# A change to a kernel

A Trainium2 kernel in Tile. Each change is traced through the code before it is run; then its result is given, and at the end why.

## The inputs

From the reference program:

~~~python
kernel_name = 'mk_cond_resid_d2_seqx_r2_6e4bb0'
_drawn_inputs = setup_inputs
def setup_inputs(seed: int=0):
    np.random.seed(seed)
    _w = jnp.asarray
    def _rec_inputs():
        import jax
        import jax.numpy as jnp
        _rk = jax.random.key(seed)
        x = -1.528e-05 + 0.9999 * jax.random.normal(jax.random.fold_in(_rk, 1), (128, 128, 512), jnp.float32)
        _lenS = 128 - jax.random.randint(jax.random.fold_in(_rk, 7), (128,), 0, max(1, 128 // 4) + 1, jnp.int32)
        _lenS2 = 128 - jax.random.randint(jax.random.fold_in(_rk, 8), (128,), 0, max(1, 128 // 4) + 1, jnp.int32)
        cond_1024 = -0.00608245 + 1.00131 * jax.random.normal(jax.random.fold_in(_rk, 11), (128, 512), jnp.float32)
        return (x, cond_1024)
    x, cond_1024 = _rec_inputs()
    def _L0_cond_setup():
        import jax, jax.numpy as jnp
        import numpy as np
        LATENT = 512
        key = jax.random.key(seed)
        k1, k2, k3, k4 = jax.random.split(key, 4)
        B, T, D = (64, 256, LATENT)
        h_t = jax.random.normal(k1, (B, D), dtype=jnp.float32)
        z = jax.random.normal(k2, (B, T, D), dtype=jnp.float32)
        bound = 1.0 / np.sqrt(2 * D)
        W = jax.random.uniform(k3, (D, 2 * D), minval=-bound, maxval=bound, dtype=jnp.float32)
        b = jax.random.uniform(k4, (D,), minval=-bound, maxval=bound, dtype=jnp.float32)
        alpha = jnp.full((D,), 0.1, dtype=jnp.float32)
        return {'h_t': h_t, 'z': z, 'W': W, 'b': b, 'alpha': alpha}
    _L0_cond_all = _L0_cond_setup()
    _L0_cond_in = {k: v for k, v in _L0_cond_all.items() if k in ('W', 'b', 'alpha')}
    del _L0_cond_all
    def _L1_cond_setup():
        import jax, jax.numpy as jnp
        import numpy as np
        N, T, D, H = (64, 256, 512, 512)
        key = jax.random.key(seed)
        k1, k2, k3, k4 = jax.random.split(key, 4)
        x = jax.random.normal(k1, (N, T, D), dtype=jnp.float32)
        h0 = jax.random.normal(k2, (N, H), dtype=jnp.float32)
        Wx = jax.random.normal(k3, (D, H), dtype=jnp.float32) / jnp.sqrt(jnp.float32(D))
        Wh = jax.random.normal(k4, (H, H), dtype=jnp.float32) / jnp.sqrt(jnp.float32(H))
        b = jnp.zeros((H,), dtype=jnp.float32)
        return {'x': x, 'h0': h0, 'Wx': Wx, 'Wh': Wh, 'b': b}
    _L1_cond_all = _L1_cond_setup()
    _L1_cond_in = {k: v for k, v in _L1_cond_all.items() if k in ('Wx', 'Wh', 'b')}
    del _L1_cond_all
    return {'x': x, 'cond_1024': cond_1024, 'L0_cond_W': _L0_cond_in['W'], 'L0_cond_b': _L0_cond_in['b'], 'L0_cond_alpha': _L0_cond_in['alpha'], 'L1_cond_Wx': _L1_cond_in['Wx'], 'L1_cond_Wh': _L1_cond_in['Wh'], 'L1_cond_b': _L1_cond_in['b']}
def setup_inputs(seed=0):
    import zlib
    import numpy as np
    out = dict(_drawn_inputs(seed))
    spreads = {'L0_cond_alpha': (0.10000000149011612, 0.6), 'L1_cond_b': (0.0, 0.1)}
    factors = {'L0_cond_b': 26.719}
    for name, (base, spread) in spreads.items():
        noise = np.random.default_rng([zlib.crc32(name.encode()), seed]).standard_normal(out[name].shape)
        drawn = base * np.exp(spread * noise) if base else spread * noise
        out[name] = jnp.asarray(drawn.astype(out[name].dtype))
    for name, factor in factors.items():
        out[name] = (out[name] * factor).astype(out[name].dtype)
    return out
~~~

## The kernel

This version passes the check below.

~~~python
from contextlib import ExitStack
import concourse.bass as bass
import concourse.tile as tile
from concourse import mybir
from concourse._compat import with_exitstack
F32 = mybir.dt.float32
AF = mybir.ActivationFunctionType
ALU = mybir.AluOpType
@with_exitstack
def kernel_body(
    ctx: ExitStack,
    tc: tile.TileContext,
    x: bass.AP,
    cond: bass.AP,
    w0: bass.AP,
    b0: bass.AP,
    alpha: bass.AP,
    wx1: bass.AP,
    wh1: bass.AP,
    b1: bass.AP,
    out: bass.AP,
):
    nc = tc.nc
    N, T, D = x.shape
    P = 128
    C = D // P
    Q = 4
    S = 32
    G = 4
    H = G // 2
    NG = T // G
    LAG = 2 * G
    assert N == P and D == Q * C * S and T % G == 0
    const = ctx.enter_context(tc.tile_pool(name="const", bufs=1))
    xpool = ctx.enter_context(tc.tile_pool(name="xpool", bufs=6))
    opool = ctx.enter_context(tc.tile_pool(name="opool", bufs=3))
    tpool = ctx.enter_context(tc.tile_pool(name="tpool", bufs=5))
    spool = ctx.enter_context(tc.tile_pool(name="spool", bufs=1))
    cpool = ctx.enter_context(tc.tile_pool(name="cpool", bufs=2))
    hpool = ctx.enter_context(tc.tile_pool(name="hpool", bufs=2))
    work = ctx.enter_context(tc.tile_pool(name="work", bufs=2))
    psum = ctx.enter_context(tc.tile_pool(name="psum", bufs=1, space=bass.MemoryType.PSUM))
    plan = []
    def at(time, fn, *args):
        plan.append((time, len(plan), fn, args))
    STATE, PRODUCT = 3.57, 1.73
    def share(t):
        g, k = divmod(t, G)
        return (((), (), (), (5, 6)) if g == 0 else ((0, 1), (2, 3), (4, 5), (6,)))[k]
    start, clock = [], 24.3
    for t in range(T + LAG + 4):
        start.append(clock)
        g = t // G
        layers = (t < T) + (t >= LAG)
        groups = (g + 1 < NG) + (1 <= g <= NG)
        busy = STATE * layers + PRODUCT * len(share(t)) * groups + (STATE + 0.6 if t < G - 1 else 0.0)
        clock += max(busy, STATE + (3.0 if t < T else 0.7))
    x_in = {}
    x_view = x.rearrange("(a i) t (q r) -> t q i a r", i=S, q=Q)
    o_view = out.rearrange("(a i) t (q r) -> t q i a r", i=S, q=Q)
    both = (nc.sync, nc.scalar)
    def load_x(t, engines=(nc.sync,)):
        x_in[t] = xpool.tile([P, C, P], F32, tag="x", name=f"x_{t}")
        for q in range(Q):
            engines[q % len(engines)].dma_start(out=x_in[t][q * S : (q + 1) * S], in_=x_view[t, q])
    def store(t, o):
        for q in range(Q):
            engine = both[q % 2] if t == T - 1 else nc.sync
            engine.dma_start(out=o_view[t, q], in_=o[q * S : (q + 1) * S])
    w_in = {}
    def load_w0(h, name):
        view = w0.rearrange("(a i) (h q r) -> h q i a r", i=S, h=2, q=Q)[h]
        tile_ = tpool.tile([P, C, G, P], F32, tag="T", name=f"{name}_in")
        w_in[name] = tile_.rearrange("p a m r -> p (a m) r")
        for q in range(Q):
            both[q % 2].dma_start(out=w_in[name][q * S : (q + 1) * S], in_=view[q])
    def load_w1(w, name):
        view = w.rearrange("(q c j) n -> q j c n", q=Q, c=C)
        tile_ = tpool.tile([P, C, G, P], F32, tag="T", name=f"{name}_in")
        w_in[name] = tile_.rearrange("p c m r -> p c (m r)")
        for q in range(Q):
            nc.sync.dma_start(out=w_in[name][q * S : (q + 1) * S], in_=view[q])
    rows = const.tile([S, 3, S], F32, tag="rows", name="rows")
    turned = const.tile([S, 3, S], F32, tag="turned", name="turned")
    per_feature = const.tile([P, 3, C], F32, tag="per_feature", name="per_feature")
    leak = const.tile([P, C], F32, tag="leak", name="leak")
    cond_in = work.tile([P, C, P], F32, tag="s", name="cond_in")
    condT = const.tile([P, C, P], F32, tag="condT", name="condT")
    def load_small():
        nc.gpsimd.memset(rows, 0.0)
        for i, v in enumerate((b0, alpha, b1)):
            nc.gpsimd.dma_start(
                out=rows[: Q * C, i], in_=v.rearrange("(a j) -> a j", j=S)
            )
        cond_view = cond.rearrange("(a i) (q r) -> q i a r", i=S, q=Q)
        for q in range(Q):
            nc.gpsimd.dma_start(out=cond_in[q * S : (q + 1) * S], in_=cond_view[q])
    def small_vectors():
        nc.vector.transpose(turned, rows)
        for q in range(Q):
            nc.vector.tensor_copy(
                per_feature[q * S : (q + 1) * S], turned[:, :, q * C : (q + 1) * C]
            )
        nc.vector.tensor_scalar(leak, per_feature[:, 1], -1.0, 1.0, ALU.mult, ALU.add)
    def from_natural(dst, src):
        nc.vector.transpose(
            dst.rearrange("p c (a i) -> p c a i", i=S), src.rearrange("p a (c j) -> p c a j", j=S)
        )
    def to_natural(dst, src):
        nc.vector.transpose(
            dst.rearrange("p a (c j) -> p c a j", j=S), src.rearrange("p c (a i) -> p c a i", i=S)
        )
    def transpose_w0(w_T, name, kc):
        nc.vector.transpose(
            w_T[:, kc].rearrange("p m (q i) -> p m q i", i=S),
            w_in[name].rearrange("p (q m) (c j) -> p c m q j", q=Q, j=S)[:, kc],
        )
    def permute_w1(w_P, name, kc):
        nc.scalar.copy(
            w_P[:, kc].rearrange("p m (q j) -> p m q j", q=Q),
            w_in[name][:, kc].rearrange("p (q m j) -> p m q j", q=Q, m=C),
        )
    class Layer:
        def __init__(self, name, bias):
            self.name, self.bias = name, bias
            self.sums, self.kept, self.bank, self.pre, self.state = {}, {}, {}, {}, {}
            self.w = const.tile([P, C, C, P], F32, tag=f"w{name}", name=f"w{name}")
            self.wh = const.tile([P, C, C, P], F32, tag=f"wh{name}", name=f"wh{name}")
            self.right = {1: self.block(0, 0), 2: self.block(1, 0), 3: self.block(1, 1)}
            for i in (4, 5, 6, 7):
                self.right[i] = const.tile([P, 2, 2, P], F32, tag=f"w{name}{i}", name=f"w{name}{i}")
        def block(self, k, n):
            return self.w[:, 2 * k : 2 * k + 2, 2 * n : 2 * n + 2, :]
        def combine_weights(self, i, eng):
            r, b = self.right, self.block
            one, two = {
                5: (b(0, 1), b(0, 0)), 6: (b(1, 1), r[5]), 7: (b(1, 1), b(0, 1)), 4: (b(1, 0), r[6])
            }[i]
            eng.tensor_tensor(r[i], one, two, ALU.subtract)
        def act(self, g, i, k):
            return ring[g][:, 2 * k : 2 * k + 2, H * i : H * i + H, :]
        def add_up(self, g, i):
            n, a, s = self.name, lambda i, k: self.act(g, i, k), self.sums
            s[g, i] = spool.tile([P, 2, H, P], F32, tag=f"s{n}_{i}", name=f"s{n}_{g}_{i}")
            if i == 1:
                nc.gpsimd.tensor_tensor(s[g, i], a(1, 0), a(1, 1), ALU.add)
            else:
                one, two = {
                    2: (s[g, 1], a(0, 0)), 3: (a(0, 0), a(1, 0)), 4: (a(0, 1), s.get((g, 2)))
                }[i]
                nc.gpsimd.tensor_tensor(s[g, i], one, two, ALU.subtract)
        def left(self, g, i):
            if i in (1, 2, 4):
                return self.act(g, *{1: (0, 0), 2: (0, 1), 4: (1, 1)}[i])
            return self.sums[g, {5: 1, 6: 2, 7: 3, 3: 4}[i]]
        def multiply(self, g, i, tag, first):
            if first:
                self.bank[tag] = psum.tile(
                    [P, 2, H * P], F32, tag=f"ps{tag}{self.name}", name=f"ps{tag}{self.name}_{g}_{i}"
                )
            ps, a, w = self.bank[tag], self.left(g, i), self.right[i]
            for m in range(2):
                for c in range(2):
                    nc.tensor.matmul(
                        ps[:, m], w[:, c, m, :], a[:, c],
                        start=first and m == 0 and c == 0, stop=c == 1, skip_group_check=True,
                    )
        def evacuate(self, dst, tag, half):
            for m in range(2):
                f = 2 * half + m
                nc.scalar.activation(
                    dst[:, m].rearrange("p h b -> p (h b)"), self.bank[tag][:, m], AF.Identity,
                    bias=self.bias[:, f : f + 1],
                )
        def keep(self, g, i, tag, half):
            s = spool.tile([P, 2, H, P], F32, tag=f"k{self.name}_{i}", name=f"k{self.name}_{g}_{i}")
            self.evacuate(s, tag, half)
            self.kept[i] = s
        def result(self, g, i, half):
            self.pre[g, i, half] = cpool.tile(
                [P, 2, H, P], F32, tag=f"c{self.name}_{i}{half}", name=f"c{self.name}_{g}_{i}{half}",
                bufs=1 + i,
            )
            return self.pre[g, i, half]
        def add(self, g, i, half, tag, kept):
            flat = lambda s: s.rearrange("p m h b -> p m (h b)")
            nc.vector.tensor_tensor(
                flat(self.result(g, i, half)), self.bank[tag], flat(self.kept[kept]), ALU.add
            )
        def last(self, g):
            self.evacuate(self.result(g, 1, 0), "x", 0)
        def products(self, g, places, time):
            if not 0 <= g < NG:
                return time
            order = (
                (1, "x", True, self.keep, (g, "p1", "x", 0)),
                (5, "v", True, self.keep, (g, "p5", "v", 1)),
                (6, "x", False, self.keep, (g, "u2", "x", 1)),
                (3, "v", False, self.add, (g, 0, 1, "v", "u2")),
                (7, "x", False, self.add, (g, 1, 1, "x", "p5")),
                (2, "v", True, self.add, (g, 0, 0, "v", "p1")),
                (4, "x", False, self.last, (g,)),
            )
            for place in places:
                i, tag, first, fn, args = order[place]
                at(time, self.multiply, g, i, tag, first)
                time += PRODUCT
                at(time + 0.05, fn, *args)
            return time
        def from_inputs(self, t, half):
            g, k = divmod(t, G)
            return self.pre[g, k // H, half][:, :, k % H]
        def state_bank(self, t, half):
            self.state[t, half] = psum.tile(
                [P, 2, P], F32, tag=f"ps{half}{self.name}", name=f"ps{half}{self.name}_{t}"
            )
            return self.state[t, half]
        def seed(self, t, half):
            nc.scalar.copy(self.state_bank(t, half), self.from_inputs(t, half))
        def state_product(self, t, half, h):
            alone = (t, half) not in self.state
            ps = self.state_bank(t, half) if alone else self.state[t, half]
            for m in range(2):
                for c in range(C):
                    nc.tensor.matmul(
                        ps[:, m], self.wh[:, c, 2 * half + m, :], h[t - 1][:, c],
                        start=alone and m == 0 and c == 0, stop=c == C - 1, skip_group_check=True,
                    )
        def input_product(self, t):
            g, k = divmod(t, G)
            ps = [self.state_bank(t, half) for half in range(2)]
            for c in range(C):
                for m in range(C):
                    nc.tensor.matmul(
                        ps[m // 2][:, m % 2], self.w[:, c, m, :], ring[g][:, c, k],
                        start=c == 0 and m % 2 == 0, stop=False, skip_group_check=True,
                    )
    L0, L1 = Layer("a", per_feature[:, 0]), Layer("b", per_feature[:, 2])
    ring = {}
    h0, h1, s0 = {-1: condT}, {-1: condT}, {}
    two = (slice(0, 2), slice(2, 4))
    def prepare_x(t):
        g, k = divmod(t, G)
        if k == 0:
            ring[g] = tpool.tile([P, C, G, P], F32, tag="T", name=f"T_{g}")
        from_natural(ring[g][:, :, k, :], x_in.pop(t))
    def at_of(t):
        g, k = divmod(t, G)
        return ring[g][:, :, k]
    def gate0(t, i):
        if i == 0:
            s0[t] = work.tile([P, C, P], F32, tag="s", name=f"s_{t}")
            h0[t] = hpool.tile([P, C, P], F32, tag="h0", name=f"h0_{t}")
        ps = L0.state.pop((t, i))
        if t < G:
            for m in range(2):
                f = 2 * i + m
                nc.scalar.activation(s0[t][:, f], ps[:, m], AF.Sigmoid, bias=L0.bias[:, f : f + 1])
        else:
            nc.scalar.activation(s0[t][:, two[i]], ps, AF.Sigmoid)
    def mix0(t, i):
        s = s0[t]
        nc.vector.tensor_tensor(s[:, two[i]], s[:, two[i]], at_of(t)[:, two[i]], ALU.mult)
        for m in (2 * i, 2 * i + 1):
            nc.vector.scalar_tensor_tensor(
                s[:, m], h0[t - 1][:, m], leak[:, m : m + 1], s[:, m], ALU.mult, ALU.add
            )
    def tanh0(t, i):
        nc.scalar.activation(h0[t][:, two[i]], s0[t][:, two[i]], AF.Tanh)
    def residual(t, i, h):
        r = at_of(t)[:, two[i]]
        nc.gpsimd.tensor_tensor(r, r, h[t][:, two[i]], ALU.add)
    def tanh1(t, i):
        if i == 0:
            h1[t] = hpool.tile([P, C, P], F32, tag="h1", name=f"h1_{t}")
        ps = L1.state.pop((t, i))
        if t == 0:
            first = work.tile([P, 2, P], F32, tag="first", name=f"first_{i}")
            nc.vector.tensor_tensor(first, ps, L1.from_inputs(t, i), ALU.add)
            ps = first
        nc.scalar.activation(h1[t][:, two[i]], ps, AF.Tanh)
    def finish(t):
        o = opool.tile([P, C, P], F32, tag="o", name=f"o_{t}")
        to_natural(o, at_of(t))
        store(t, o)
    at(0.0, load_small)
    at(0.1, load_w0, 1, "wz")
    at(0.2, load_x, 0, both)
    for n, t in enumerate((4, 5, 6, 7)):
        at(0.3 + 0.01 * n, load_x, t, (both[t % 2],))
    at(0.4, load_w0, 0, "wh0")
    at(0.5, load_x, 1)
    at(9.0, small_vectors)
    at(9.5, prepare_x, 0)
    at(9.51, load_x, 2)
    for kc in range(C):
        at(10.0 + 0.6 * kc, transpose_w0, L0.w, "wz", kc)
    at(11.9, L0.input_product, 0)
    for t, time in ((4, 12.6), (5, 13.3), (6, 14.7), (7, 15.4)):
        at(time, prepare_x, t)
    for i, time in ((5, 14.0), (6, 16.1), (7, 16.8), (4, 17.5)):
        at(time, L0.combine_weights, i, nc.vector)
    for i, time in ((1, 16.2), (2, 17.4), (4, 18.7), (3, 20.0)):
        at(time, L0.add_up, 1, i)
    L0.products(1, (0,), 14.4)
    L0.products(1, (1, 2, 3, 4), 17.4)
    at(18.2, from_natural, condT, cond_in)
    for kc in range(C):
        at(18.9 + 0.6 * kc, transpose_w0, L0.wh, "wh0", kc)
    at(start[0] + 1.0, prepare_x, 1)
    at(start[0] + 1.01, load_x, 3)
    at(start[0] + 1.02, load_w1, wx1, "wx")
    at(start[0] + 1.03, load_w1, wh1, "wh1")
    at(start[1] + 1.0, prepare_x, 2)
    at(start[2] + 1.0, prepare_x, 3)
    for kc in range(C):
        at(start[2] + 6.0 + 1.5 * kc, permute_w1, L1.w, "wx", kc)
        at(start[5] + 5.0 + 1.5 * kc, permute_w1, L1.wh, "wh1", kc)
    for n, i in enumerate((5, 6, 7, 4)):
        at(start[3] + 4.5 + 1.3 * n, L1.combine_weights, i, nc.gpsimd)
    for t in range(T + LAG):
        g, k = divmod(t, G)
        now = start[t]
        if t + 3 * G < T + G and t + 2 * G < T:
            at(now + 0.01, load_x, t + 2 * G)
        if t < T:
            for i in range(2):
                end = now + STATE * (1 + i) / 2
                at(now + STATE * i / 2, L0.state_product, t, i, h0)
                at(end + 0.05, gate0, t, i)
                at(end + 0.5, mix0, t, i)
                at(end + 1.75, tanh0, t, i)
                if t + 1 >= G and t + 1 < T:
                    due = start[G] - 1.5 + 0.4 * i if t == G - 1 else end + 2.2
                    at(due, L0.seed, t + 1, i)
                at(end + 2.3, residual, t, i, h0)
            now += STATE
        if t < G - 1:
            at(now + 0.6, L0.input_product, t + 1)
            now += STATE
        u = t - LAG
        if u >= 0:
            for i in range(2):
                end = now + STATE * (1 + i) / 2
                at(now + STATE * i / 2, L1.state_product, u, i, h1)
                at(end + 0.05, tanh1, u, i)
                if u + 1 < T:
                    at(end + 0.5, L1.seed, u + 1, i)
                at(end + 0.6, residual, u, i, h1)
            at(end + 1.4, finish, u)
            now += STATE
        now = L0.products(g + 1, share(t), now)
        now = L1.products(g - 1, share(t), now)
        if t < G:
            at((start[2] + 1.1, start[3] + 0.5, start[3] + 1.2, start[3] + 4.5)[t], prepare_x, t + LAG)
        elif t + LAG < T:
            at(0.45 * start[t] + 0.55 * start[t + 1], prepare_x, t + LAG)
        if k == G - 1:
            a, b, c = start[t + 1], start[t + 2], start[t + 3]
            for i, due0, due1 in (
                (1, a - 0.25 * (a - start[t]), max(a - 0.12 * (a - start[t]), start[t] + STATE + 2.4)),
                (2, a + 0.07 * (b - a), a + 0.2 * (b - a)),
                (4, a + 0.55 * (b - a), a + 0.65 * (b - a)),
                (3, b + 0.45 * (c - b), b + 0.55 * (c - b)),
            ):
                if g + 2 < NG:
                    at(due0, L0.add_up, g + 2, i)
                if g < NG:
                    at(due1, L1.add_up, g, i)
    with tc.manual_schedule():
        for _, _, fn, args in sorted(plan, key=lambda p: p[:2]):
            fn(*args)
_INS = [
    "x", "cond_1024", "L0_cond_W", "L0_cond_b", "L0_cond_alpha",
    "L1_cond_Wx", "L1_cond_Wh", "L1_cond_b",
]
_OUTS = [((128, 128, 512), "float32")]
def kernel(**inputs):
    import numpy as _np
    import concourse.bacc as _bacc
    import concourse.tile as _tile
    from concourse import mybir as _mybir
    from concourse.bass_utils import run_bass_kernel_spmd as _run
    nc = _bacc.Bacc("TRN2", target_bir_lowering=False, num_devices=1)
    arrays, args = {}, []
    for name in _INS:
        a = _np.ascontiguousarray(inputs[name])
        arrays[f"in_{name}_dram"] = a
        args.append(nc.dram_tensor(f"in_{name}_dram", a.shape, _mybir.dt.from_np(a.dtype), kind="ExternalInput").ap())
    for i, (shape, dtype) in enumerate(_OUTS):
        dt = _mybir.dt.from_np(_np.dtype(dtype))
        args.append(nc.dram_tensor(f"out_{i}_dram", shape, dt, kind="ExternalOutput").ap())
    with _tile.TileContext(nc) as tc:
        kernel_body(tc, *args)
    r = _run(nc, [arrays], core_ids=[0])
    got = tuple(r.results[0][f"out_{i}_dram"] for i in range(len(_OUTS)))
    return got[0]
~~~

## The check

Each version is built for the chip and then run in the instruction-level simulator with its race detector on. The run must end, and the outputs must be finite and agree with the reference within bounds. A version can fail by a data race, a semaphore race, a deadlock, NaN or inf, wrong values, a read of memory that it has not written, or a refusal by the build. The simulator fills memory that was never written with NaN and refuses most reads of bytes that still belong to an earlier tile. Tile gives a tile its slot at its first write; tiles of one tag take their slots in the order in which the code first writes them, while other ready work may be reordered; a deadlock over slots is found when the kernel is built. The race detector takes semaphore waits and drains, with what follows from them, as order. Queue order serves between TensorE's matmuls and transposes, except in the row-tile case below; on another engine it does not order a compute instruction's write after an earlier compute instruction's read, whatever the distance. It also counts as data races, when nothing orders them, two engines on one PSUM bank and 32-partition quadrant, reads included; two matmuls from different row tiles of one tiling mode into one bank and quadrant; and two Pool instructions in which different Q7 cores both read or both write the same 16 partitions, the cores being counted from each operand's start partition. A wait on an engine's compute instruction covers its earlier compute instructions. Most reads of SBUF or PSUM bytes last written under another tensor's name are refused, padding included.

## Change 1, to the kernel above

~~~diff
--- before.py
+++ after.py
@@ -29,31 +29,39 @@
     G = 4
     H = G // 2
     NG = T // G
-    LAG = 2 * G
+    AHEAD = 2 * G
+    LAG = 2 * G + 1
     assert N == P and D == Q * C * S and T % G == 0
     const = ctx.enter_context(tc.tile_pool(name="const", bufs=1))
-    xpool = ctx.enter_context(tc.tile_pool(name="xpool", bufs=6))
+    xpool = ctx.enter_context(tc.tile_pool(name="xpool", bufs=5))
     opool = ctx.enter_context(tc.tile_pool(name="opool", bufs=3))
     tpool = ctx.enter_context(tc.tile_pool(name="tpool", bufs=5))
     spool = ctx.enter_context(tc.tile_pool(name="spool", bufs=1))
-    cpool = ctx.enter_context(tc.tile_pool(name="cpool", bufs=2))
+    cpool = ctx.enter_context(tc.tile_pool(name="cpool", bufs=1))
     hpool = ctx.enter_context(tc.tile_pool(name="hpool", bufs=2))
     work = ctx.enter_context(tc.tile_pool(name="work", bufs=2))
     psum = ctx.enter_context(tc.tile_pool(name="psum", bufs=1, space=bass.MemoryType.PSUM))
     plan = []
     def at(time, fn, *args):
         plan.append((time, len(plan), fn, args))
-    STATE, PRODUCT = 3.57, 1.73
-    def share(t):
+    STATE, PRODUCT, DEEP = 3.57, 1.73, 1.56
+    OUTER = 1, 5, 6, 3, 7, 2, 4
+    def shares(t):
         g, k = divmod(t, G)
-        return (((), (), (), (5, 6)) if g == 0 else ((0, 1), (2, 3), (4, 5), (6,)))[k]
+        if t < 5:
+            return {3: [(0, 1, OUTER[5:6])], 4: [(0, 1, OUTER[6:])]}.get(t, [])
+        said = (
+            [(1, g - 2, OUTER[4:])], [(0, g + 1, OUTER[:4])],
+            [(0, g + 1, OUTER[4:])], [(1, g - 1, OUTER[:4])],
+        )[k]
+        return [x for x in said if 0 <= x[1] < NG]
     start, clock = [], 24.3
     for t in range(T + LAG + 4):
         start.append(clock)
-        g = t // G
         layers = (t < T) + (t >= LAG)
-        groups = (g + 1 < NG) + (1 <= g <= NG)
-        busy = STATE * layers + PRODUCT * len(share(t)) * groups + (STATE + 0.6 if t < G - 1 else 0.0)
+        busy = STATE * layers + (STATE + 0.6 if t < G - 1 else 0.0)
+        for layer, g, which in shares(t):
+            busy += (DEEP if layer == 0 and g > 1 else PRODUCT) * len(which)
         clock += max(busy, STATE + (3.0 if t < T else 0.7))
     x_in = {}
     x_view = x.rearrange("(a i) t (q r) -> t q i a r", i=S, q=Q)
@@ -120,45 +128,59 @@
             w_P[:, kc].rearrange("p m (q j) -> p m q j", q=Q),
             w_in[name][:, kc].rearrange("p (q m j) -> p m q j", q=Q, m=C),
         )
+    PAIRS = {
+        "left": {1: (0, 0), 2: (0, 1), 4: (1, 1)}, "right": {1: (0, 0), 2: (1, 0), 3: (1, 1)},
+    }
+    SUM = {5: 0, 6: 1, 7: 2, 3: 3}
+    COMBINATION = {5: 0, 6: 1, 7: 2, 4: 3}
+    def sums(eng, out, a, which):
+        one, two, op = {
+            5: (lambda: a(1, 0), lambda: a(1, 1), ALU.add),
+            6: (lambda: out(0), lambda: a(0, 0), ALU.subtract),
+            7: (lambda: a(0, 0), lambda: a(1, 0), ALU.subtract),
+            3: (lambda: a(0, 1), lambda: out(1), ALU.subtract),
+        }[which]
+        eng.tensor_tensor(out(SUM[which]), one(), two(), op)
+    def combinations(eng, out, b, which):
+        one, two = {
+            5: (lambda: b(0, 1), lambda: b(0, 0)),
+            6: (lambda: b(1, 1), lambda: out(0)),
+            7: (lambda: b(1, 1), lambda: b(0, 1)),
+            4: (lambda: b(1, 0), lambda: out(1)),
+        }[which]
+        eng.tensor_tensor(out(COMBINATION[which]), one(), two(), ALU.subtract)
+    banks = {}
+    def bank(tag, name):
+        banks[tag] = psum.tile([P, 4, P], F32, tag=tag, name=f"{tag}_{name}")
     class Layer:
-        def __init__(self, name, bias):
-            self.name, self.bias = name, bias
-            self.sums, self.kept, self.bank, self.pre, self.state = {}, {}, {}, {}, {}
+        X, V, V2 = "B0", "B1", "A1"
+        def __init__(self, name):
+            self.name = name
+            self.S, self.kept, self.pre, self.state = {}, {}, {}, {}
             self.w = const.tile([P, C, C, P], F32, tag=f"w{name}", name=f"w{name}")
             self.wh = const.tile([P, C, C, P], F32, tag=f"wh{name}", name=f"wh{name}")
-            self.right = {1: self.block(0, 0), 2: self.block(1, 0), 3: self.block(1, 1)}
-            for i in (4, 5, 6, 7):
-                self.right[i] = const.tile([P, 2, 2, P], F32, tag=f"w{name}{i}", name=f"w{name}{i}")
+            self.wc = const.tile([P, 4, 2, 2, P], F32, tag=f"wc{name}", name=f"wc{name}")
         def block(self, k, n):
             return self.w[:, 2 * k : 2 * k + 2, 2 * n : 2 * n + 2, :]
-        def combine_weights(self, i, eng):
-            r, b = self.right, self.block
-            one, two = {
-                5: (b(0, 1), b(0, 0)), 6: (b(1, 1), r[5]), 7: (b(1, 1), b(0, 1)), 4: (b(1, 0), r[6])
-            }[i]
-            eng.tensor_tensor(r[i], one, two, ALU.subtract)
+        def combine_weights(self, which, eng):
+            combinations(eng, lambda j: self.wc[:, j], self.block, which)
         def act(self, g, i, k):
             return ring[g][:, 2 * k : 2 * k + 2, H * i : H * i + H, :]
-        def add_up(self, g, i):
-            n, a, s = self.name, lambda i, k: self.act(g, i, k), self.sums
-            s[g, i] = spool.tile([P, 2, H, P], F32, tag=f"s{n}_{i}", name=f"s{n}_{g}_{i}")
-            if i == 1:
-                nc.gpsimd.tensor_tensor(s[g, i], a(1, 0), a(1, 1), ALU.add)
-            else:
-                one, two = {
-                    2: (s[g, 1], a(0, 0)), 3: (a(0, 0), a(1, 0)), 4: (a(0, 1), s.get((g, 2)))
-                }[i]
-                nc.gpsimd.tensor_tensor(s[g, i], one, two, ALU.subtract)
+        def add_up(self, g, which):
+            if which == 5:
+                self.S[g] = spool.tile(
+                    [P, 4, 2, H, P], F32, tag=f"s{self.name}", name=f"s{self.name}_{g}"
+                )
+            sums(nc.gpsimd, lambda j: self.S[g][:, j], lambda i, k: self.act(g, i, k), which)
         def left(self, g, i):
-            if i in (1, 2, 4):
-                return self.act(g, *{1: (0, 0), 2: (0, 1), 4: (1, 1)}[i])
-            return self.sums[g, {5: 1, 6: 2, 7: 3, 3: 4}[i]]
+            return self.S[g][:, SUM[i]] if i in SUM else self.act(g, *PAIRS["left"][i])
+        def right(self, i):
+            return self.wc[:, COMBINATION[i]] if i in COMBINATION else self.block(*PAIRS["right"][i])
         def multiply(self, g, i, tag, first):
             if first:
-                self.bank[tag] = psum.tile(
-                    [P, 2, H * P], F32, tag=f"ps{tag}{self.name}", name=f"ps{tag}{self.name}_{g}_{i}"
-                )
-            ps, a, w = self.bank[tag], self.left(g, i), self.right[i]
+                bank(tag, f"{self.name}_{g}_{i}")
+            ps = banks[tag].rearrange("p (m h) b -> p m (h b)", m=2)
+            a, w = self.left(g, i), self.right(i)
             for m in range(2):
                 for c in range(2):
                     nc.tensor.matmul(
@@ -169,50 +191,45 @@
             for m in range(2):
                 f = 2 * half + m
                 nc.scalar.activation(
-                    dst[:, m].rearrange("p h b -> p (h b)"), self.bank[tag][:, m], AF.Identity,
-                    bias=self.bias[:, f : f + 1],
+                    dst[:, 2 * m : 2 * m + 2], banks[tag][:, 2 * m : 2 * m + 2], AF.Identity,
+                    bias=per_feature[:, 2, f : f + 1],
                 )
         def keep(self, g, i, tag, half):
-            s = spool.tile([P, 2, H, P], F32, tag=f"k{self.name}_{i}", name=f"k{self.name}_{g}_{i}")
+            s = spool.tile([P, 4, P], F32, tag=f"k{self.name}_{i}", name=f"k{self.name}_{g}_{i}")
             self.evacuate(s, tag, half)
             self.kept[i] = s
         def result(self, g, i, half):
             self.pre[g, i, half] = cpool.tile(
-                [P, 2, H, P], F32, tag=f"c{self.name}_{i}{half}", name=f"c{self.name}_{g}_{i}{half}",
-                bufs=1 + i,
+                [P, 4, P], F32, tag=f"c{self.name}_{i}{half}", name=f"c{self.name}_{g}_{i}{half}"
             )
             return self.pre[g, i, half]
         def add(self, g, i, half, tag, kept):
-            flat = lambda s: s.rearrange("p m h b -> p m (h b)")
-            nc.vector.tensor_tensor(
-                flat(self.result(g, i, half)), self.bank[tag], flat(self.kept[kept]), ALU.add
-            )
-        def last(self, g):
-            self.evacuate(self.result(g, 1, 0), "x", 0)
-        def products(self, g, places, time):
-            if not 0 <= g < NG:
-                return time
-            order = (
-                (1, "x", True, self.keep, (g, "p1", "x", 0)),
-                (5, "v", True, self.keep, (g, "p5", "v", 1)),
-                (6, "x", False, self.keep, (g, "u2", "x", 1)),
-                (3, "v", False, self.add, (g, 0, 1, "v", "u2")),
-                (7, "x", False, self.add, (g, 1, 1, "x", "p5")),
-                (2, "v", True, self.add, (g, 0, 0, "v", "p1")),
-                (4, "x", False, self.last, (g,)),
-            )
-            for place in places:
-                i, tag, first, fn, args = order[place]
+            nc.vector.tensor_tensor(self.result(g, i, half), banks[tag], self.kept[kept], ALU.add)
+        def last(self, g, tag):
+            self.evacuate(self.result(g, 1, 0), tag, 0)
+        def products(self, g, which, time):
+            X, V, V2 = self.X, self.V, self.V2
+            plan_of = {
+                1: (X, True, self.keep, (g, "p1", X, 0)),
+                5: (V, True, self.keep, (g, "p5", V, 1)),
+                6: (X, False, self.keep, (g, "u2", X, 1)),
+                3: (V, False, self.add, (g, 0, 1, V, "u2")),
+                7: (X, False, self.add, (g, 1, 1, X, "p5")),
+                2: (V2, True, self.add, (g, 0, 0, V2, "p1")),
+                4: (X, False, self.last, (g, X)),
+            }
+            for i in which:
+                tag, first, fn, args = plan_of[i]
                 at(time, self.multiply, g, i, tag, first)
                 time += PRODUCT
                 at(time + 0.05, fn, *args)
             return time
         def from_inputs(self, t, half):
             g, k = divmod(t, G)
-            return self.pre[g, k // H, half][:, :, k % H]
+            return self.pre[g, k // H, half][:, k % H :: H]
         def state_bank(self, t, half):
             self.state[t, half] = psum.tile(
-                [P, 2, P], F32, tag=f"ps{half}{self.name}", name=f"ps{half}{self.name}_{t}"
+                [P, 2, P], F32, tag=f"r{half}{self.name}", name=f"r{half}{self.name}_{t}"
             )
             return self.state[t, half]
         def seed(self, t, half):
@@ -226,16 +243,142 @@
                         ps[:, m], self.wh[:, c, 2 * half + m, :], h[t - 1][:, c],
                         start=alone and m == 0 and c == 0, stop=c == C - 1, skip_group_check=True,
                     )
+    INNER = 1, 2, 6, 3, 7, 4, 5
+    class DeepLayer(Layer):
+        X, V, V2 = "A0", "B0", "B0"
+        def __init__(self, name):
+            super().__init__(name)
+            self.wi = const.tile([P, 2, 4, 4, P], F32, tag=f"wi{name}", name=f"wi{name}")
+            self.inner, self.parts = {}, {}
+        def combine_inner(self, kind, which, eng):
+            out = self.wi[:, kind]
+            if kind == 0:
+                w = self.w.rearrange("p (k a) (n b) f -> p a b k n f", a=2, b=2)
+                out = out.rearrange("p (k n) j f -> p j k n f", k=2)
+                combinations(eng, lambda j: out[:, j], lambda a, b: w[:, a, b], which)
+            else:
+                combinations(eng, lambda j: out[:, :, j], lambda a, b: self.wc[:, :, a, b], which)
+        def add_up_inner(self, g, kind, which, eng):
+            if kind == 0 and which == 5:
+                self.inner[g] = spool.tile([P, 2, 4, 4, P], F32, tag="inner", name=f"inner_{g}")
+            out = self.inner[g][:, kind]
+            if kind == 0:
+                x = ring[g].rearrange("p (k a) (i b) n -> p b a i k n", a=2, b=2)
+                out = out.rearrange("p (i k) j n -> p j i k n", i=2)
+                sums(eng, lambda j: out[:, j], lambda b, a: x[:, b, a], which)
+            else:
+                sums(eng, lambda j: out[:, :, j], lambda b, a: self.S[g][:, :, a, b], which)
+        def left_inner(self, g, outer, i):
+            if outer in SUM:
+                if i in SUM:
+                    return self.inner[g][:, 1, SUM[outer], SUM[i]]
+                b, a = PAIRS["left"][i]
+                return self.S[g][:, SUM[outer], a, b]
+            row, col = PAIRS["left"][outer]
+            if i in SUM:
+                return self.inner[g][:, 0, 2 * row + col, SUM[i]]
+            b, a = PAIRS["left"][i]
+            return ring[g][:, 2 * col + a, 2 * row + b]
+        def right_inner(self, outer, i):
+            if outer in COMBINATION:
+                o = COMBINATION[outer]
+                if i in COMBINATION:
+                    return self.wi[:, 1, o, COMBINATION[i]]
+                return self.wc[(slice(None), o) + PAIRS["right"][i]]
+            k, n = PAIRS["right"][outer]
+            if i in COMBINATION:
+                return self.wi[:, 0, 2 * k + n, COMBINATION[i]]
+            a, b = PAIRS["right"][i]
+            return self.w[:, 2 * k + a, 2 * n + b]
+        def multiply_deep(self, g, outer, tag, first):
+            for n, i in enumerate(INNER):
+                part, place = divmod(n, 4)
+                if first and place == 0:
+                    bank(f"{tag}{part}", f"{self.name}_{g}_{outer}")
+                nc.tensor.matmul(
+                    banks[f"{tag}{part}"][:, place], self.right_inner(outer, i),
+                    self.left_inner(g, outer, i),
+                    start=first and place == 0, stop=True, skip_group_check=True,
+                )
+        def halves(self, tag, other):
+            return ((banks[f"{tag}0"], other[:, 0:4]), (banks[f"{tag}1"][:, 0:3], other[:, 4:7]))
+        def keep_deep(self, g, i, tag):
+            self.kept[i] = spool.tile([P, 7, P], F32, tag=f"k{self.name}_{i}", name=f"k{self.name}_{g}_{i}")
+            for ps, s in self.halves(tag, self.kept[i]):
+                nc.scalar.copy(s, ps)
+        def part(self, g, i, half, fresh):
+            if fresh:
+                self.parts[g, i] = cpool.tile(
+                    [P, 2, 7, P], F32, tag=f"c{self.name}_{i}", name=f"c{self.name}_{g}_{i}"
+                )
+            return self.parts[g, i][:, half]
+        def add_deep(self, g, i, half, tag, kept):
+            c = self.part(g, i, half, half == 1)
+            k = self.kept[kept]
+            for (ps, out), (_, s) in zip(self.halves(tag, c), self.halves(tag, k)):
+                nc.vector.tensor_tensor(out, ps, s, ALU.add)
+        def last_deep(self, g, tag):
+            for ps, out in self.halves(tag, self.part(g, 1, 0, False)):
+                nc.scalar.copy(out, ps)
+        def products_deep(self, g, which, time):
+            plan_of = {
+                1: ("A", True, self.keep_deep, (g, "p1", "A")),
+                5: ("B", True, self.keep_deep, (g, "p5", "B")),
+                6: ("A", False, self.keep_deep, (g, "u2", "A")),
+                3: ("B", False, self.add_deep, (g, 0, 1, "B", "u2")),
+                7: ("A", False, self.add_deep, (g, 1, 1, "A", "p5")),
+                2: ("B", True, self.add_deep, (g, 0, 0, "B", "p1")),
+                4: ("A", False, self.last_deep, (g, "A")),
+            }
+            for i in which:
+                tag, first, fn, args = plan_of[i]
+                at(time, self.multiply_deep, g, i, tag, first)
+                time += DEEP
+                at(time + 0.05, fn, *args)
+            return time
+        def evacuate(self, dst, tag, half):
+            nc.scalar.copy(dst, banks[tag])
+        def result(self, g, i, half):
+            return self.part(g, i, half, half == 1)[:, 0:4]
+        def gather(self, t, eng):
+            g, k = divmod(t, G)
+            c = self.parts[g, k // H]
+            if k % H == 0:
+                p1_p5 = c[:, :, 0:7:6]
+                eng.tensor_tensor(c[:, :, 2:4], c[:, :, 2:4], p1_p5, ALU.add)
+            else:
+                eng.tensor_tensor(c[:, :, 4], c[:, :, 4], c[:, :, 2], ALU.add)
+        def bank_of(self, t):
+            self.state[t] = psum.tile([P, 2, 4, P], F32, tag="ra", name=f"ra_{t}")
+            return self.state[t][:, :, 0:2]
+        def seed_deep(self, t):
+            g, k = divmod(t, G)
+            c = self.parts[g, k // H]
+            out = self.bank_of(t)
+            if g == 1:
+                nc.scalar.copy(out, c[:, :, k % H : 4 : H])
+            elif k % H == 0:
+                nc.vector.tensor_tensor(out, c[:, :, 0:3:2], c[:, :, 1:4:2], ALU.add)
+            else:
+                u3 = c[:, :, 4:5].broadcast_to([P, 2, 2, P])
+                nc.vector.tensor_tensor(out, c[:, :, 5:7], u3, ALU.add)
+        def state_product(self, t, half, h):
+            for m in range(2):
+                for c in range(C):
+                    nc.tensor.matmul(
+                        self.state[t][:, half, m], self.wh[:, c, 2 * half + m, :], h[t - 1][:, c],
+                        start=False, stop=c == C - 1, skip_group_check=True,
+                    )
         def input_product(self, t):
             g, k = divmod(t, G)
-            ps = [self.state_bank(t, half) for half in range(2)]
+            ps = self.bank_of(t)
             for c in range(C):
                 for m in range(C):
                     nc.tensor.matmul(
-                        ps[m // 2][:, m % 2], self.w[:, c, m, :], ring[g][:, c, k],
+                        ps[:, m // 2, m % 2], self.w[:, c, m, :], ring[g][:, c, k],
                         start=c == 0 and m % 2 == 0, stop=False, skip_group_check=True,
                     )
-    L0, L1 = Layer("a", per_feature[:, 0]), Layer("b", per_feature[:, 2])
+    L0, L1 = DeepLayer("a"), Layer("b")
     ring = {}
     h0, h1, s0 = {-1: condT}, {-1: condT}, {}
     two = (slice(0, 2), slice(2, 4))
@@ -251,13 +394,11 @@
         if i == 0:
             s0[t] = work.tile([P, C, P], F32, tag="s", name=f"s_{t}")
             h0[t] = hpool.tile([P, C, P], F32, tag="h0", name=f"h0_{t}")
-        ps = L0.state.pop((t, i))
-        if t < G:
-            for m in range(2):
-                f = 2 * i + m
-                nc.scalar.activation(s0[t][:, f], ps[:, m], AF.Sigmoid, bias=L0.bias[:, f : f + 1])
-        else:
-            nc.scalar.activation(s0[t][:, two[i]], ps, AF.Sigmoid)
+        for m in range(2):
+            f = 2 * i + m
+            nc.scalar.activation(
+                s0[t][:, f], L0.state[t][:, i, m], AF.Sigmoid, bias=per_feature[:, 0, f : f + 1]
+            )
     def mix0(t, i):
         s = s0[t]
         nc.vector.tensor_tensor(s[:, two[i]], s[:, two[i]], at_of(t)[:, two[i]], ALU.mult)
@@ -290,7 +431,7 @@
         at(0.3 + 0.01 * n, load_x, t, (both[t % 2],))
     at(0.4, load_w0, 0, "wh0")
     at(0.5, load_x, 1)
-    at(9.0, small_vectors)
+    at(12.5, small_vectors)
     at(9.5, prepare_x, 0)
     at(9.51, load_x, 2)
     for kc in range(C):
@@ -300,10 +441,10 @@
         at(time, prepare_x, t)
     for i, time in ((5, 14.0), (6, 16.1), (7, 16.8), (4, 17.5)):
         at(time, L0.combine_weights, i, nc.vector)
-    for i, time in ((1, 16.2), (2, 17.4), (4, 18.7), (3, 20.0)):
+    for i, time in ((5, 16.2), (6, 17.4), (3, 18.7), (7, 20.0)):
         at(time, L0.add_up, 1, i)
-    L0.products(1, (0,), 14.4)
-    L0.products(1, (1, 2, 3, 4), 17.4)
+    L0.products(1, OUTER[:1], 14.4)
+    L0.products(1, OUTER[1:5], 17.4)
     at(18.2, from_natural, condT, cond_in)
     for kc in range(C):
         at(18.9 + 0.6 * kc, transpose_w0, L0.wh, "wh0", kc)
@@ -314,15 +455,17 @@
     at(start[1] + 1.0, prepare_x, 2)
     at(start[2] + 1.0, prepare_x, 3)
     for kc in range(C):
-        at(start[2] + 6.0 + 1.5 * kc, permute_w1, L1.w, "wx", kc)
-        at(start[5] + 5.0 + 1.5 * kc, permute_w1, L1.wh, "wh1", kc)
+        at(start[3] + 5.0 + 0.5 * kc, permute_w1, L1.w, "wx", kc)
+        at(start[4] + 5.0 + 0.5 * kc, permute_w1, L1.wh, "wh1", kc)
     for n, i in enumerate((5, 6, 7, 4)):
-        at(start[3] + 4.5 + 1.3 * n, L1.combine_weights, i, nc.gpsimd)
+        at(start[1] + 1.3 * n, L0.combine_inner, 0, i, nc.gpsimd)
+        at(start[2] + 1.3 * n, L0.combine_inner, 1, i, nc.gpsimd)
+        at(start[5] + 1.3 * n, L1.combine_weights, i, nc.gpsimd)
     for t in range(T + LAG):
         g, k = divmod(t, G)
         now = start[t]
-        if t + 3 * G < T + G and t + 2 * G < T:
-            at(now + 0.01, load_x, t + 2 * G)
+        if AHEAD <= t + AHEAD < T:
+            at(now + 0.01, load_x, t + AHEAD)
         if t < T:
             for i in range(2):
                 end = now + STATE * (1 + i) / 2
@@ -330,10 +473,11 @@
                 at(end + 0.05, gate0, t, i)
                 at(end + 0.5, mix0, t, i)
                 at(end + 1.75, tanh0, t, i)
-                if t + 1 >= G and t + 1 < T:
-                    due = start[G] - 1.5 + 0.4 * i if t == G - 1 else end + 2.2
-                    at(due, L0.seed, t + 1, i)
                 at(end + 2.3, residual, t, i, h0)
+            if G <= t + 1 < T:
+                if t + 1 >= 2 * G:
+                    at(now + 1.0, L0.gather, t + 1, nc.vector)
+                at(start[G] - 0.9 if t == G - 1 else end + 1.74, L0.seed_deep, t + 1)
             now += STATE
         if t < G - 1:
             at(now + 0.6, L0.input_product, t + 1)
@@ -345,28 +489,34 @@
                 at(now + STATE * i / 2, L1.state_product, u, i, h1)
                 at(end + 0.05, tanh1, u, i)
                 if u + 1 < T:
-                    at(end + 0.5, L1.seed, u + 1, i)
+                    at(end + 0.5 if (u + 1) % G else now + STATE + 2 * PRODUCT + 0.1, L1.seed, u + 1, i)
                 at(end + 0.6, residual, u, i, h1)
             at(end + 1.4, finish, u)
             now += STATE
-        now = L0.products(g + 1, share(t), now)
-        now = L1.products(g - 1, share(t), now)
+        for layer, group, which in shares(t):
+            if layer == 1:
+                now = L1.products(group, which, now)
+            elif group == 1:
+                now = L0.products(group, which, now)
+            else:
+                now = L0.products_deep(group, which, now)
         if t < G:
-            at((start[2] + 1.1, start[3] + 0.5, start[3] + 1.2, start[3] + 4.5)[t], prepare_x, t + LAG)
-        elif t + LAG < T:
-            at(0.45 * start[t] + 0.55 * start[t + 1], prepare_x, t + LAG)
-        if k == G - 1:
-            a, b, c = start[t + 1], start[t + 2], start[t + 3]
-            for i, due0, due1 in (
-                (1, a - 0.25 * (a - start[t]), max(a - 0.12 * (a - start[t]), start[t] + STATE + 2.4)),
-                (2, a + 0.07 * (b - a), a + 0.2 * (b - a)),
-                (4, a + 0.55 * (b - a), a + 0.65 * (b - a)),
-                (3, b + 0.45 * (c - b), b + 0.55 * (c - b)),
-            ):
-                if g + 2 < NG:
-                    at(due0, L0.add_up, g + 2, i)
-                if g < NG:
-                    at(due1, L1.add_up, g, i)
+            at((start[2] + 1.1, start[3] + 0.5, start[3] + 1.2, start[3] + 4.5)[t], prepare_x, t + AHEAD)
+        elif t + AHEAD < T:
+            at(max(start[t] + 2 * STATE + 1.5, 0.3 * start[t] + 0.7 * start[t + 1]), prepare_x, t + AHEAD)
+        if k == 0 and t > 0:
+            a, b = start[t], start[t + 1]
+            at_ = lambda f: a + f * (b - a)
+            if g + 1 < NG:
+                for i, f in ((5, 0.0), (6, 0.12), (3, 0.4), (7, 0.5)):
+                    at(at_(f), L0.add_up, g + 1, i)
+                for i, f in ((5, 0.5), (6, 0.56), (3, 0.62), (7, 0.68)):
+                    at(at_(f), L0.add_up_inner, g + 1, 0, i, nc.vector)
+                for i, time in ((5, at_(0.85)), (6, at_(0.92)), (3, b + 0.01), (7, b + 0.02)):
+                    at(time, L0.add_up_inner, g + 1, 1, i, nc.vector)
+            if 0 <= g - 1 < NG:
+                for i, time in ((5, b + 0.5), (6, b + 7.0), (3, start[t + 2] + 0.5), (7, start[t + 2] + 7.0)):
+                    at(time, L1.add_up, g - 1, i)
     with tc.manual_schedule():
         for _, _, fn, args in sorted(plan, key=lambda p: p[:2]):
             fn(*args)
~~~

### Trace

1. Hunks in order.
   - `LAG` goes from 8 to 9, and `AHEAD` = 8 takes over the prefetch. `xpool` bufs 6→5, `cpool` bufs→1. `shares` is new.
   - `Layer` gets one `wc`, one `S`, and shared PSUM tags A0, A1, B0, B1.
   - `DeepLayer` adds `wi`, `inner`, `parts`, tag `ra` and seven-way inner products.
   - `gate0` always applies the bias. `small_vectors` moves from 9.0 to 12.5.
   - Sums, seeds and `prepare_x` are re-timed.

2. PSUM space. A0, A1, B0 and B1 are [P,4,P] fp32, one 2 KiB bank each. `r0b` and `r1b` take one bank each. `ra` is [P,2,4,P], two banks. The total is 8 of 8, so it fits.

3. SBUF bytes per partition.
   - const: `w`, `wh` and `wc` for two layers 49152, `wi` 16384, `condT` 2048, small tiles 864 with 32-byte padding; 68448.
   - xpool 10240, opool 6144, tpool 40960.
   - spool: `sa`, `sb` 16384, `inner` 16384, `ka` 3×3584, `kb` 3×2048; 49664.
   - cpool: `ca` 2×7168, `cb` 4×2048; 22528. hpool 8192, work 6144.
   - Sum 212320. The Trainium skill gives 224 KiB less 16 KiB of DMA scratch, about 208 KiB. It fits by about 500 bytes; a sixth x slot would not.

4. Bank hand-over between layers. For t=4g+k, k=3 runs L1 group g-1 products 1,5,6,3 and the next k=0 runs 7,2,4. k=1 and k=2 run L0 group g+1. No L0 product falls between the two L1 halves, and `last` is emitted before the next `bank(...)`. Group 1 ends at t=4 on A0; deep group 2 begins at t=5. No tag is reopened early.

5. Accumulate bits.
   - In `multiply_deep`, `start=first and place == 0` clears each bank once; places 1..3 find clear bits and overwrite, and later outer products add. B1/A1 column 3 is never read (`[:, 0:3]`).
   - Could `state_product` with `start=False` lose the seed? `input_product` for t=0..3 starts both banks of `ra` and sets columns 0..255. `ra` has one slot, so the bits stay set, and seeds from t=4 are added to. By the PSUM rule of the Trainium skill, engine writes leave the bits alone. Closed.

6. Inner algebra. `INNER` places p1,p2,p6,p3,p7,p4,p5 at 0..6.
   - Even gather: slot 2 = p6+p1 = u2, slot 3 = p3+p5. The seed adds slots (0,2) to (1,3): p1+p2 and u2+p3+p5.
   - Odd gather: slot 4 = p7+u2 = u3. The seed gives p4+u3 and p5+u3. These are the same four formulas as the outer level.
   - Indices: `2*row+col` matches "(i k)", and `2*k+n` matches "(k n)". `S[g][:, :, a, b]` matches feature a, time b.

7. Bias. L0 `evacuate` and `keep_deep` now copy without bias, and `gate0` adds `per_feature[:, 0]` at every t. L1 keeps bias on p1, p5, u2 and `last`, once per output block. `small_vectors` at 12.5 precedes the first reader at start[0] = 24.3.

8. Producer before consumer, in plan order.
   - Group 1: S 5,6,3,7 at 16.2, 17.4, 18.7, 20.0; multiplies 5,6,3,7 at 17.4, 19.13, 20.86, 22.59. Product 2 is added at start[3]+5.35, and `seed_deep(4)` runs at start[3]+5.67.
   - Group 2: t=4 emits `add_up` from start[4], inner kind 0 by 0.68, kind 1 up to start[5]+0.02; the first deep multiply is at start[5]+3.57.
   - L1 group 0: sums until start[6]+7, with start[7] = start[6]+8.25. Its boundary seed comes 0.05 after `add(0,0)`. Last group 31 runs at t=131 and 132; u=124 comes at t=133.
   - For the deep groups, the L0 sums and products read raw x for group g+1 during group g, before its residual.

9. Ring slots. At t=12, `finish(3)` is emitted at start+2·STATE+1.4 and `prepare_x(20)`, opening T_5, at +1.5 or later. Live tiles are then T_1..T_5: five. T_3 takes the slot of `wx_in`, last read at start[3]+6.5; T_4 that of `wh1_in`.

10. x slots with five buffers. Order: x_0, x_4, x_5, x_6, x_7, then `load_x(1)` at 0.5. Does the sixth deadlock? It needs the slot of x_0, read by `prepare_x(0)` at 9.5, later in the plan. That transpose is the first Vector work, and its own DMAs precede `load_x(1)` on both queues. Weights at 0.1 and 0.4 are also ahead. x_2 similarly waits for `prepare_x(4)`, whose x_4 is already loaded. The sync queue stalls with no cycle, provided other ready work passes the blocked write. How `manual_schedule` treats this is not printed.

11. `ca_1` at t=6. No L1 phase runs there, so product 7 starts at start[6]+3.57 and its add opens group 2's `ca_1` at +5.18. `seed_deep(7)` still reads group 1's `ca_1` at +5.31. Is that a cycle? The add is on Vector and the seed is a Scalar copy. Scalar work ahead of it (`gate0(6,*)`, `tanh0(6,0)`) needs only Vector `mix0` emitted by +4.07, before the add. The add waits for the seed, and the seed waits for nothing behind the add. From t=10 on, L1 work puts the add after the seed. Again this is a stall, unless slots follow strict plan order.

12. Other one-slot tags. `ca_0` is reopened at 4g+1 after `seed_deep(4g+1)`. `cb` tags are reopened at 4g+3 and 4g+4 after their last seeds. `inner` and `S` are reopened after their last multiplies.

13. Operand legality. Vector adds take at most one PSUM input; Pool operands are all SBUF. Patterns have at most three free dims after the partition. Outputs in PSUM are fp32. `gather` overlaps its input exactly or not at all.

14. Weighing. Arithmetic, bits, banks and space close. The only real exposure is the two slot inversions of steps 10 and 11, of which the x_1 load would be met first, at build, as a deadlock. With per-engine queues neither forms a cycle: `prepare_x(0)` and the Scalar `seed_deep(7)` are ready independently. The riskiest new access is the seeded accumulation in `ra`, closed by the `start=` in `input_product`. The forecast is a pass, with deadlock as the alternative.

Verdict before the run: it passes the check (chance of passing: 66 in 100).

### Result

The version read memory that it had not written, or went out of bounds.

~~~text
RuntimeError: Attempt to read data for sbuf tensor sb_31_13592 (id: 1145) accessed memory that's potentially conflicting with
  - sb_30_13312 (line 171, id: 1123)
~~~

## Trying a fix

The message says that a read for `sb_31` touched bytes still belonging to `sb_30`. Line 171 is `self.S[g] = spool.tile(`, so these are Layer 1's sums of groups 31 and 30, sharing the one slot of tag `sb`. `L1.add_up` 3 reads `out(1)`, which 6 writes. For group 31, t=128, 6 is planned at `b + 7.0` = start[129]+7.0 and 3 at start[130]+0.5. Step 129 has one state product and no shares, so it lasts only 0.7 + 3.57 = 4.27. Thus 6 falls at start[130]+2.73, after 3, which reads the old part 1. The added `(6, b + 7.0)` sets this off. A repair must keep 6 before 3 in short steps. Capping that time does so and leaves all other groups alone; sum 7, at start[131]+2.73, still precedes its product.

~~~diff
--- before.py
+++ after.py
@@ -516,5 +516,6 @@
                     at(time, L0.add_up_inner, g + 1, 1, i, nc.vector)
             if 0 <= g - 1 < NG:
-                for i, time in ((5, b + 0.5), (6, b + 7.0), (3, start[t + 2] + 0.5), (7, start[t + 2] + 7.0)):
+                six = min(b + 7.0, start[t + 2] + 0.4)
+                for i, time in ((5, b + 0.5), (6, six), (3, start[t + 2] + 0.5), (7, start[t + 2] + 7.0)):
                     at(time, L1.add_up, g - 1, i)
     with tc.manual_schedule():
~~~

For group 31 the order becomes 5 at start[129]+0.5, 6 at start[130]+0.4, 3 at start[130]+0.5, so part 1 is written before it is read. The next shortest step, 125, lasts 7.14, so every other group keeps its times. No space, tag or bank changes. The products of group 31 start at start[131]+3.57, after their sums. What remains is a race or a value error that the early stop hid. Chance of passing: 90 in 100.

The patched version passed the check.

The run confirms the reordering and shows no second fault; the patched version was not run on a chip. The cap cures the fault and moves only group 31's sum 6. The forecast's "next shortest step, 125" is false: step 4 lasts 6.57 and step 130 4.27. Step 125 is next only among the steps that the cap spans. Sum 7 keeps its fixed offset, harmless at these lengths.

## Why change 1 failed

The deciding rule is in the code: the read of a part precedes its producer in emission order. Before the change, the second, third and fourth sums of Layer 1 stood at fractions of step lengths, which keep their order at any positive length. A chip would be harmed too: sum 3 would use group 30's values and corrupt group 31 (not run).

The trace in hindsight. Step 8 failed. For L1 it checked group 0, "sums until start[6]+7, with start[7] = start[6]+8.25", then wrote of the tail only "Last group 31 runs at t=131 and 132; u=124 comes at t=133". It compared the sums with their multiplies but not with each other, and assumed that the listed order 5, 6, 3, 7 survives the sort. The entry `3: (lambda: a(0, 1), lambda: out(1), ALU.subtract)` shows the dependence. Its sentence "Its boundary seed comes 0.05 after `add(0,0)`" is also false for group 0: `L1.seed` is planned only for `u + 1` of 1 or more, and `tanh1` adds the inputs at t = 0. The 0.05 holds from group 1 on. In step 7 the first reader after `small_vectors` is `gate0(0, 0)` at start[0]+1.84, not at start[0]; the order it concludes holds.

Step 14's "only real exposure is the two slot inversions" is false. Those inversions, in steps 10 and 11, did not deadlock: the run reached a simulator read, and the patched version keeps both. The byte total of step 3 and the algebra of step 6 recount correctly.

In the first kernel `L1.add_up` used fractions of step lengths, with a `max` only on the first sum. At the tail the step t = 127 lasts 8.87, so that first sum comes at 0.88 of it, start[127] + 7.81, which is later than start[127] + 5.97 and still before the others.

To carry over. When emission order comes from sorting computed times, sort dependent operations by hand in the last, shortest steps as well as the first. If a producer stands at a fixed offset from the start of one step and its consumer at an offset from the start of the next, the producer's offset must stay below the length of the shortest such step plus the consumer's offset: here 7.0 against 4.27 + 0.5.
